# A change to a kernel

A Trainium2 kernel in raw Bass. Each change is traced through the code before it is run; then its result is given, and at the end why.

## The inputs

From the reference program:

~~~python
kernel_name = 'mk_flamingo_gated_d1_seqx_r2_5f55a1'
~~~

The reference program's inputs, by name, type and shape:

~~~text
x: float32 [8, 512, 512]
ctx_1024: float32 [8, 512, 512]
g_xattn: float32 [1]
g_ffn: float32 [1]
L0_xattn_wqg: float32 [512]
L0_xattn_bqg: float32 [512]
L0_xattn_wkg: float32 [512]
L0_xattn_bkg: float32 [512]
L0_xattn_wvg: float32 [512]
L0_xattn_bvg: float32 [512]
L0_xattn_wql: float32 [512]
L0_xattn_bql: float32 [512]
L0_xattn_wkl: float32 [512]
L0_xattn_bkl: float32 [512]
L0_xattn_wvl: float32 [512]
L0_xattn_bvl: float32 [512]
L0_xattn_wp: float32 [512]
L0_xattn_bp: float32 [512]
L0_ffn_w1: float32 [2048, 512]
L0_ffn_b1: float32 [2048]
L0_ffn_w2: float32 [512, 2048]
L0_ffn_b2: float32 [512]
~~~

## The kernel

This version passes the check below. Parts that the changes do not touch are left out, as marked.

~~~python
from contextlib import ExitStack
import concourse.bass as bass
from concourse import mybir
P = 128
F32 = mybir.dt.float32
BF16 = mybir.dt.bfloat16
ALU = mybir.AluOpType
ACT = mybir.ActivationFunctionType
AX = mybir.AxisListType
RMAX = bass.bass_isa.ReduceOp.max
EPS = 1e-5
QP = 127.0
MIN_RANGE = 1e-6
MAGIC = 12582912.0
def gated_xattn_ffn(nc, x, ctx, ctxT, gates, cols, bp, b2, wk, bk_blocks, wk_blocks, bq_rows, w1T, w2T, out):
    B, N, D = x.shape
    HID = w1T.shape[1]
    NH = D // P
    NT = N // P
    KH = HID // P
    T = B * NT
    SCALE = float(D) ** -0.5
    PIECES = 8
    PW = NH * HID // PIECES
    SLOTS = 3
    CH = 4
    CW = KH // CH * N
    SPILLED = B - SLOTS
    MAXIMA = B * CH - 2 + 2 * KH // CH
    HEAD = P + 1
# ... lines 31 to 36 left out
    spill = nc.dram_tensor("spilled_hidden", (SPILLED * CH, P, CW), F32, kind="Internal").ap()
    with ExitStack() as es:
        def sb(name, shape, dt):
            return es.enter_context(nc.sbuf_tensor(name, shape, dt))
        def sem(name):
            return es.enter_context(nc.semaphore(name))
        X = sb("X", [P, B, NT, D], F32)
# ... lines 44 to 46 left out
        mid = sb("mid", [P, 3072], F32)
        ident = sb("ident", [P, P], F32)
# ... lines 49 to 57 left out
        half = sb("half", [P, T], F32)
# ... lines 59 to 66 left out
        Z = sb("Z", [P, 2 * NH], F32)
# ... lines 68 to 82 left out
        def cut(n):
            place[0] += n
            assert place[0] <= 2 * CH * CW
            return flat[:, place[0] - n:place[0]]
# ... lines 87 to 110 left out
        b2t = mid[:, 0:512]
        hq = w1q[:, :].rearrange("p (c k n) -> p c k n", c=CH, n=N)
        WQ, BQ, WV, BV = \
            [[colv[:, (4 * g + c) * NH:(4 * g + c + 1) * NH] for g in range(2)] for c in range(4)]
        WP = colv[:, 8 * NH:9 * NH]
        B1 = colv[:, 9 * NH:9 * NH + KH]
        PS = es.enter_context(nc.psum_tensor("PS", [P, 8, 512], F32))
        psG = PS[:, 0:2, 0:2 * HEAD].rearrange("p a (h e) -> p a h e", h=2)
        psR = PS[:, 0:2, :].rearrange("p a (h e) -> p (a h) e", e=P)
        psT = PS[:, 2:4, :].rearrange("p a (h e) -> p (a h) e", e=P)
        psK = PS[0:40, 4, :]
        psA = PS[0:8, 4, 0:P]
        psC = PS[:, 4, :]
        def out_bank(b, i):
            return (5, 6, 7, b - (B - 2) if isinstance(b, int) and b >= B - 2 else 2)[i]
        H_BANK = [0, 1, 2, 3, 6, 7]
        def hidden_bank(s, h):
            return H_BANK[(KH * s + h) % len(H_BANK)]
        assert KH * SLOTS % len(H_BANK) == 0
        psX = PS[:, 4:6, :].bitcast(BF16).rearrange("p a (k n) -> p (a k) n", n=N)
        cols_in, gates_in, wk_in, bp_in, blocks_in, b2_in = (sem(n) for n in
            ("cols_in", "gates_in", "wk_in", "bp_in", "blocks_in", "b2_in"))
# ... lines 133 to 156 left out
        w1_step, w1y_done, w1q_done = (sem(n) for n in ("w1_step", "w1y_done", "w1q_done"))
        w1_all, w2_all, x_all, h_all = (sem(n) for n in ("w1_all", "w2_all", "x_all", "h_all"))
        w2_step, w2y_done, w2q_done = (sem(n) for n in ("w2_step", "w2y_done", "w2q_done"))
        xs_step, xs_pow, scales = (sem(n) for n in ("xs_step", "xs_pow", "scales"))
        y_done, xq_done, xT_done, xqT_done = (sem(n) for n in ("y_done", "xq_done", "xT_done", "xqT_done"))
# ... lines 162 to 164 left out
        hs_step, hscale = sem("hs_step"), sem("hscale")
        b2_done, xb_done, hy_done, hq_done = (sem(n) for n in ("b2_done", "xb_done", "hy_done", "hq_done"))
# ... lines 167 to 169 left out
        def loads(b, s):
            return (b - s) * 8 + 16
        def squared(b):
            return q_sb.rearrange("p i h d -> p i (h d)") if isinstance(b, int) and b == B - 1 else sq_sb
        def on(b):
            return not isinstance(b, int) or 0 <= b < B
        def wait(eng, semaphore, n):
            if not isinstance(n, int) or n > 0:
                eng.wait_ge(semaphore, n)
        def steps(eng, body):
            for b in range(-2, 2):
                body(b, b % 2)
            with eng.Fori(0, (B - 4) // 2) as j:
                for s in range(2):
                    body(2 * j + 2 + s, s)
            for b in range(B - 2, B + 2):
                body(b, b % 2)
        def groups(eng, body):
            with eng.Fori(0, B // SLOTS) as j:
                for s in range(SLOTS):
                    body(SLOTS * j + s, s, j, False)
            for g in range(B // SLOTS * SLOTS, B):
                body(g, g % SLOTS, g // SLOTS, g == B - 1)
        def positions(eng, body):
            with eng.Fori(0, 2) as j:
                for k in range(SLOTS):
                    body(SLOTS * j + k, j * -SPILLED + (SPILLED + k), (SPILLED + k) % SLOTS, j,
                         j if k % 2 == 0 else j * -1 + 1)
            for p in range(2 * SLOTS, B):
                body(p, (p + SPILLED) % B, (p + SPILLED) % SLOTS, p // SLOTS, p % 2)
        def out_parts(p, i):
            return [(0, D // 2), (D // 2, D // 2)] if isinstance(p, int) and (p, i) == (B - 1, NT - 1) else [(0, D)]
        block = es.enter_context(nc.Block())
        @block.sync
        def _(sp):
            def load_x(b, s):
                wait(sp, bn_done, 4 * (b - 1))
                sp.dma_start(X[:, b, :, :], x_v[b]).then_inc(x_in[s], 16)
            def load_k(b, s):
                wait(sp, ks_step, 3 * (b - 1))
                wait(sp, g_done, b - 1)
                sp.dma_start(k_sb[s][:, :, :, 0:P],
                             ctx_v[b].rearrange("p i (h e) -> p i h e", h=NH)).then_inc(k_in[s], 16)
            def load_cT(b, s):
                wait(sp, o_done, 4 * (b - 1))
                sp.dma_start(cT_sb[s], ctxT[b]).then_inc(cT_in[s], 16)
            def load_w2(q):
                sp.wait_ge(w1q_done, q + 1)
                sp.dma_start(w_stage[:, bass.ds(q * PW, PW)].rearrange("p (k n) -> p k n", n=D),
                             w2_v[q]).then_inc(w2_in[2 * q // PIECES], 16)
            sp.dma_start(X[:, 0, 0:2, :], x_v[0][:, 0:2, :]).then_inc(first_in, 16)
            sp.dma_start(X[:, 0, 2:4, :], x_v[0][:, 2:4, :]).then_inc(x_in[0], 16)
            sp.dma_start(colv[:, :], cols).then_inc(cols_in, 16)
            sp.dma_start(tg[:, :], gates.to_broadcast([P, 2])).then_inc(gates_in, 16)
            sp.dma_start(wk_rows.rearrange("p j e -> p (j e)"), wk.to_broadcast([P, 2 * D])).then_inc(wk_in, 16)
            load_k(0, 0)
            sp.dma_start(bpt, bp.to_broadcast([P, D])).then_inc(bp_in, 16)
            sp.wait_ge(zeroed, 3)
            sp.dma_start(Rh[0:8, :], bk_blocks).then_inc(blocks_in, 16)
# ... lines 229 to 232 left out
            def load_w1(k):
                sp.dma_start(w_stage.rearrange("p (k a n) -> p k a n", k=NH, n=PW)[:, k], w1_v[:, k]).then_inc(w1_in[k], 16)
# ... lines 235 to 282 left out
        def _(pool):
# ... lines 284 to 295 left out
            for s in range(2):
                nc.gpsimd.memset(k_sb[s][:, :, :, P:HEAD], 1.0).then_inc(consts, 1)
            pool.wait_ge(zeroed, 5)
            nc.gpsimd.memset(own[0:4, 0:1], 1.0).then_inc(consts, 1)
            nc.gpsimd.memset(own[0:4, 1:2], 0.0).then_inc(consts, 1)
            nc.gpsimd.affine_select(out=ident[:, :], in_=ident[:, :], compare_op=ALU.not_equal, fill=1.0, base=0,
                                    pattern=[[-1, P]], channel_multiplier=1).then_inc(ident_ready, 1)
            def diagonals(b):
                wait(pool, t_done, b)
                pool.wait_ge(rw_done, b + 1)
                nc.gpsimd.tensor_tensor(pfence[:, :], half[:, 0:1], half[:, 0:1], ALU.add).then_inc(fence_done, 1)
                for j in range(2 * NH):
                    nc.gpsimd.tensor_scalar(dg_sb[:, j, :], ident[:, :], rw[:, j:j + 1], 1.0,
                                            ALU.mult, ALU.mult).then_inc(dg_done, 1)
            def add_row(b):
                pool.wait_ge(csb_done, b + 1)
                for i in range(NT // 2 if isinstance(b, int) and b == B - 1 else 0, NT):
                    nc.gpsimd.tensor_tensor(X[:, b, i, :], X[:, b, i, :], c_sb, ALU.add).then_inc(xc_done, 1)
            def rstd_x(b):
                pool.wait_ge(ln1_done, 2 * b + 2)
                wait(pool, q_done, 4 * b)
                wait(pool, fence_done, b - 1)
                nc.gpsimd.tensor_tensor(rstd1[:, :], ve1[:, :], half[:, 0:NT], ALU.pow).then_inc(pow_done, 1)
                pool.wait_ge(pow_done, b + 1)
                nc.gpsimd.tensor_tensor(nmr1[:, :], nmean1[:, :], rstd1[:, :], ALU.mult).then_inc(nmr_done, 1)
            def key_sum(b, s):
                pool.wait_ge(k_in[s], loads(b, s))
                wait(pool, sk_done, b)
                k = k_sb[s]
                nc.gpsimd.tensor_tensor(ksum, k[:, 0, :, 0:P], k[:, 1, :, 0:P], ALU.add).then_inc(ks_step, 1)
                for i in range(2, NT):
                    pool.wait_ge(ks_step, 3 * b + i - 1)
                    nc.gpsimd.tensor_tensor(ksum, ksum, k[:, i, :, 0:P], ALU.add).then_inc(ks_step, 1)
            def rstd_out(b):
                pool.wait_ge(ve_done, b + 1)
                nc.gpsimd.tensor_tensor(rstd[:, bass.ds(4 * b, 4)], ssq[:, bass.ds(4 * b, 4)], half[:, 0:4],
                                        ALU.pow).then_inc(rstd_done, 1)
            def step(b, s):
                if on(b) and not (isinstance(b, int) and b == B - 1):
                    diagonals(b)
                if on(b + 2):
                    rstd_x(b + 2)
                if on(b - 1):
                    add_row(b - 1)
                if on(b + 2):
                    key_sum(b + 2, s)
                if isinstance(b, int) and b == 1:
                    pool.wait_ge(w1_step, 5)
                    nc.gpsimd.partition_all_reduce(W1ALL, W1MAX, P, RMAX).then_inc(w1_all, 1)
                if on(b - 2):
                    rstd_out(b - 2)
            pool.wait_ge(consts, 4)
            pool.wait_ge(ident_ready, 1)
            steps(pool, step)
            pool.wait_ge(xs_step, 3)
            nc.gpsimd.partition_all_reduce(XALL, XMAX, P, RMAX).then_inc(x_all, 1)
            pool.wait_ge(x_all, 1)
            nc.gpsimd.tensor_tensor(XROOT, XALL, PHALF, ALU.pow).then_inc(xs_pow, 1)
            pool.wait_ge(w2_step, 5)
            nc.gpsimd.partition_all_reduce(W2ALL, W2MAX, P, RMAX).then_inc(w2_all, 1)
            pool.wait_ge(w2_step, 7)
            pool.wait_ge(mxd_done, B)
            for n, q in enumerate((3, 2, 0, 1)):
                w = w_stage[:, q * CW:(q + 1) * CW]
                nc.gpsimd.tensor_scalar(w, w, ISW2, MAGIC, ALU.mult, ALU.add).then_inc(w2y_done, 1)
                pool.wait_ge(w2y_done, n + 1)
                nc.gpsimd.tensor_scalar(w2q[:, q * CW:(q + 1) * CW], w, -MAGIC, 1.0,
                                        ALU.add, ALU.mult).then_inc(w2q_done, 1)
            pool.wait_ge(hs_step, 1)
            nc.gpsimd.partition_all_reduce(HALL, HMAX, P, RMAX).then_inc(h_all, 1)
            pool.wait_ge(b2_done, 1)
            def position(p, g, s, turn, par):
                xg = X[:, g, :, :]
                nc.gpsimd.tensor_tensor(xg, xg, b2t.rearrange("p (i d) -> p i d", i=1).to_broadcast([P, NT, D]),
                                        ALU.add).then_inc(xb_done, 1)
            positions(pool, position)
        @block.scalar
        def _(act):
            act.wait_ge(gates_in, 16)
            nc.scalar.activation(tg[:, :], tg[:, :], ACT.Tanh).then_inc(tanh_ready, 1)
            def squares(b):
                if not (isinstance(b, int) and b == B - 1):
                    wait(act, mxd_done, b)
                for i in range(NT):
                    act.wait_ge(nm_done, 4 * b + i + 1)
                    nc.scalar.activation(squared(b)[:, i, :], X[:, b, i, :], ACT.Square,
                                         bias=nmean[:, bass.ds(4 * b + i, 1)],
                                         accum_out=ssq[:, bass.ds(4 * b + i, 1)]).then_inc(sq_done, 1)
            def quantise_w1(q):
                w = w_stage[:, bass.ds(q * PW, PW)]
                nc.scalar.activation(w, w, ACT.Copy, scale=ISW1, bias=MAGIC).then_inc(w1y_done, 1)
                act.wait_ge(w1y_done, q + 1)
                nc.scalar.activation(w1q[:, bass.ds(q * PW, PW)], w, ACT.Copy, bias=-MAGIC).then_inc(w1q_done, 1)
            def weights_out(b):
                wait(act, c_done, b)
                wait(act, m_done, 4 * b)
                act.wait_ge(t_done, b + 1)
                nc.scalar.activation(Tn_sb[:, 0:NH, :], psT[:, 0:NH, :], ACT.Copy).then_inc(tn_done, 1)
            def local_out(b, s):
                wait(act, o_done, 4 * (b - 1))
                last = isinstance(b, int) and b == B - 1
                if last:
                    nc.scalar.activation(Tn_sb[:, NH:, :], psT[:, NH:, :], ACT.Copy).then_inc(tn_done, 1)
                for h in range(NH):
                    nc.scalar.activation(M_sb[s][:, h, :], psT[:, NH + h, :], ACT.Copy,
                                         scale=WV[1][:, h:h + 1]).then_inc(tl_done, 1)
                if not last:
                    nc.scalar.activation(Tn_sb[:, NH:, :], psT[:, NH:, :], ACT.Copy).then_inc(tn_done, 1)
            def left_rows(b):
                act.wait_ge(aT_done, b + 1)
                wait(act, r_done, b)
                for g in range(2):
                    nc.scalar.activation(L_sb[0:8, g, :], psA, ACT.Copy, scale=own[0:8, g:g + 1]).then_inc(L_done, 1)
            def normalise(b):
                act.wait_ge(nmr_done, b + 1)
                wait(act, g_done, b)
                for i in range(NT):
                    nc.scalar.activation(q_sb[:, i].rearrange("p h d -> p (h d)"), X[:, b, i, :], ACT.Identity,
                                         scale=rstd1[:, i:i + 1], bias=nmr1[:, i:i + 1]).then_inc(q_done, 1)
            def constant_row(b):
                wait(act, xc_done, 4 * b)
                act.wait_ge(c_done, b + 1)
                nc.scalar.activation(c_sb, psC, ACT.Copy).then_inc(csb_done, 1)
            def exponentials(b):
                wait(act, t_done, b)
                wait(act, rz_done, b)
                act.wait_ge(nb_done, b + 1)
                for j in range(2 * NH):
                    nc.scalar.activation(E_sb[:, j, :], S_sb[:, j, :], ACT.Exp, scale=SCALE, bias=nb[:, j:j + 1],
                                         accum_out=Z[:, j:j + 1]).then_inc(exp_done, 1)
            def step(b, s):
# ... lines 427 to 438 left out
                    exponentials(b + 1)
                if isinstance(b, int) and b == B - 1:
                    quantise_w1(b - 2)
                if on(b) and not (isinstance(b, int) and b == B - 2):
                    constant_row(b)
                if isinstance(b, int) and b == 1:
                    act.wait_ge(w1_step, 7)
                if on(b - 2) and not (isinstance(b, int) and b >= B - 1):
                    quantise_w1(b - 2)
                if isinstance(b, int) and b == B + 1:
                    quantise_w1(PIECES - 2)
                    quantise_w1(PIECES - 1)
            steps(act, step)
            act.wait_ge(t_done, B)
            act.wait_ge(scales, 1)
            def group(g, s, turn, last):
                act.wait_ge(spilled[s], 16 * CH * turn + 1)
                for h in range(KH):
                    c = h // (KH // CH)
                    if h == 0:
                        act.wait_ge(hm_done, turn * (CH * SLOTS) + 1)
                    if s == 2 and h == 0:
                        act.wait_ge(w2q_done, 4)
                    act.wait_ge(h_done, KH * g + h + 1)
                    nc.scalar.activation(ring[:, s * CH + c, (h % CH) * N:(h % CH + 1) * N], PS[:, hidden_bank(s, h), :], ACT.Gelu,
                                         scale=S1, bias=bias1[:, h:h + 1]).then_inc(gelu_done, 1)
            groups(act, group)
            act.wait_ge(h_done, KH * B)
            act.dma_start(b2t, b2.to_broadcast([P, D])).then_inc(b2_in, 16)
            act.wait_ge(hscale, 1)
            for k in range(KH // CH):
                r = ring[:, (SPILLED % SLOTS) * CH, k * N:(k + 1) * N]
                nc.scalar.activation(r, r, ACT.Copy, scale=ISH, bias=MAGIC).then_inc(hy_done, 1)
            def chunk(s, turn, c):
                act.wait_ge(back_in[s][c], 16 * turn + 1)
                r = ring[:, s * CH + c, :]
                nc.scalar.activation(r, r, ACT.Copy, scale=ISH, bias=MAGIC).then_inc(hy_done, KH // CH)
            def position(p, g, s, turn, par):
                for c in range(1, CH):
                    chunk(s, turn, c)
                if not (isinstance(p, int) and p == B - 1):
                    n = (s + 1) % SLOTS
                    chunk(n, turn + (1 if n == SPILLED % SLOTS else 0), 0)
            positions(act, position)
        @block.vector
        def _(dve):
            V = nc.vector
            dve.sem_inc(out_done, 2 * NT)
            def statistics(b, s):
                if isinstance(b, int) and b == 0:
                    dve.wait_ge(first_in, 16)
                else:
                    dve.wait_ge(x_in[s], loads(b, s))
                for i in range(NT):
                    if isinstance(b, int) and b == 0 and i == 2:
                        dve.wait_ge(x_in[s], loads(b, s))
                    V.bn_stats(st[:, i, :], X[:, b, i, :]).then_inc(bn_done, 1)
            def moments(b, part):
                if part == 0:
                    wait(dve, nmr_done, b)
                    dve.wait_ge(bn_done, 4 * b + 4)
                    V.tensor_tensor(ln[:, 0], st[:, :, 1], st[:, :, 4], ALU.add).then_inc(ln_step, 1)
                    V.tensor_tensor(ln[:, 1], st[:, :, 1], st[:, :, 4], ALU.subtract).then_inc(ln_step, 1)
                    V.tensor_tensor(ln[:, 2], st[:, :, 2], st[:, :, 5], ALU.add).then_inc(ln_step, 1)
# ... lines 503 to 511 left out
            def key_rows(b):
                dve.wait_ge(sk_done, b + 1)
                wait(dve, r_done, b)
                V.tensor_tensor(Rh[32:40, :], PS[32:40, 4, :], wkm[32:40, :], ALU.mult).then_inc(rh_done, 1)
            def columns(b, part):
                if part == 0:
                    dve.wait_ge(g_done, b + 1)
                    wait(dve, aT_done, b)
                    for g in range(2):
                        V.tensor_tensor(acol[:, NH * g:NH * g + NH].rearrange("p (a h) -> p a h", a=2),
                                        psG[:, :, :, P], WQ[g].rearrange("p (a h) -> p a h", a=2),
                                        ALU.mult).then_inc(a_step, 1)
                else:
                    dve.wait_ge(a_step, 3 * b + 2)
                    V.tensor_tensor(acol[:, :], acol[:, :], nbq[:, :], ALU.add).then_inc(a_step, 1)
            def products(b):
                wait(dve, exp_done, 8 * b)
                for g in range(2):
                    V.tensor_tensor(S_sb[:, NH * g:NH * g + NH, :].rearrange("p (a h) e -> p a h e", a=2),
                                    psG[:, :, :, 0:P],
                                    W2o[:, NH * g:NH * g + NH, :].rearrange("p (a h) e -> p a h e", a=2),
                                    ALU.mult).then_inc(gw_done, 1)
            def scores(b):
                dve.wait_ge(r_done, b + 1)
                dve.wait_ge(gw_done, 3 * b + 2)
                V.tensor_copy(fence[:, :], nbq[:, 0:1]).then_inc(gw_done, 1)
                for j in range(2 * NH):
                    V.tensor_tensor_reduce(S_sb[:, j, :], S_sb[:, j, :], psR[:, j, :], 1.0, -3.0e38, ALU.add, ALU.max,
                                           mx[:, j:j + 1]).then_inc(s_done, 1)
                dve.wait_ge(s_done, 8 * b + 8)
                V.tensor_scalar(nb[:, :], mx[:, :], -SCALE, None, ALU.mult).then_inc(nb_done, 1)
            def largest_square(b):
                if isinstance(b, int) and b == B - 1:
                    for i in range(NT):
                        dve.wait_ge(sq_done, 4 * b + i + 1)
                        mm = V.tensor_reduce(mxd[:, 4 * b + i:4 * b + i + 1], squared(b)[:, i, :], AX.X, ALU.max)
                    mm.then_inc(mxd_done, 1)
                else:
                    dve.wait_ge(sq_done, 4 * b + 4)
                    V.tensor_reduce(mxd[:, bass.ds(4 * b, 4)], sq_sb, AX.X, ALU.max).then_inc(mxd_done, 1)
                V.tensor_scalar(ssq[:, bass.ds(4 * b, 4)], ssq[:, bass.ds(4 * b, 4)], 1.0 / D, EPS,
                                ALU.mult, ALU.add).then_inc(ve_done, 1)
            def w1_max(k):
                dve.wait_ge(w1_in[k], 16)
                V.tensor_reduce(w1max4[:, k:k + 1], w_stage[:, k * HID:(k + 1) * HID], AX.X, ALU.max,
                                apply_absolute_value=True).then_inc(w1_step, 1)
                if k == NH - 1:
                    dve.wait_ge(w1_step, 4)
                    V.tensor_reduce(W1MAX, w1max4, AX.X, ALU.max).then_inc(w1_step, 1)
            def w1_scale():
                dve.wait_ge(w1_all, 1)
                V.tensor_scalar(SW1, W1ALL, MIN_RANGE, 1.0 / QP, ALU.max, ALU.mult).then_inc(w1_step, 1)
                dve.wait_ge(w1_step, 6)
                V.reciprocal(ISW1, SW1).then_inc(w1_step, 1)
            def w2_max(k):
                dve.wait_ge(w2_in[k // 2], 16 * PIECES // 2)
                V.tensor_reduce(w2max4[:, k:k + 1], w_stage[:, k * CW:(k + 1) * CW], AX.X, ALU.max,
                                apply_absolute_value=True).then_inc(w2_step, 1)
            def weights(b):
                dve.wait_ge(exp_done, 8 * b + 8)
                V.reciprocal(rZ[:, :], Z[:, :]).then_inc(rz_done, 1)
                wait(dve, dg_done, 8 * b)
                dve.wait_ge(rz_done, b + 1)
                V.tensor_tensor(rw[:, :], rZ[:, :], wp2[:, :], ALU.mult).then_inc(rw_done, 1)
                if on(b - 2):
                    means(b - 2)
            def last_diagonals(b):
                dve.wait_ge(t_done, b)
                dve.wait_ge(rw_done, b + 1)
                for j in range(2 * NH):
                    V.tensor_scalar(dg_sb[:, j, :], ident[:, :], rw[:, j:j + 1], None, ALU.mult).then_inc(dg_done, 1)
            def last_rows(b):
                dve.wait_ge(csb_done, b + 1)
                for i in range(NT // 2):
                    V.tensor_tensor(X[:, b, i, :], X[:, b, i, :], c_sb, ALU.add).then_inc(row_done, 1)
            def add_product(b, tiles):
                for i in tiles:
# ... lines 589 to 595 left out
                    V.scalar_tensor_tensor(X[:, b, i, :], PS[:, out_bank(b, i), :], 1.0, X[:, b, i, :], ALU.mult, ALU.add,
                                           accum_out=sums[:, bass.ds(4 * b + i, 1)]).then_inc(x2_done, 1)
                    if isinstance(b, int) and b == B - 1:
                        dve.wait_ge(x2_done, 4 * b + i + 1)
                        V.tensor_scalar(nmean[:, 4 * b + i:4 * b + i + 1], sums[:, 4 * b + i:4 * b + i + 1],
                                        -1.0 / D, None, ALU.mult).then_inc(nm_done, 1)
            def means(b):
                dve.wait_ge(x2_done, 4 * b + 4)
                V.tensor_scalar(nmean[:, bass.ds(4 * b, 4)], sums[:, bass.ds(4 * b, 4)],
                                -1.0 / D, None, ALU.mult).then_inc(nm_done, 4)
            def value_weights(b, s):
                dve.wait_ge(tn_done, 2 * b + 2)
                dve.wait_ge(tl_done, NH * b + NH)
                for h in range(NH):
                    V.scalar_tensor_tensor(M_sb[s][:, h, :], Tn_sb[:, h, :], WV[0][:, h:h + 1], M_sb[s][:, h, :],
                                           ALU.mult, ALU.add).then_inc(m_done, 1)
            def weight_constants():
                dve.wait_ge(cols_in, 16)
# ... lines 614 to 683 left out
            dve.wait_ge(ve_done, B)
            V.reciprocal(sums[:, :], ssq[:, :]).then_inc(xs_step, 1)
            dve.wait_ge(mxd_done, B)
            dve.wait_ge(xs_step, 1)
            V.tensor_tensor(mxd[:, :], mxd[:, :], sums[:, :], ALU.mult).then_inc(xs_step, 1)
            dve.wait_ge(xs_step, 2)
            V.tensor_reduce(XMAX, mxd[:, :], AX.X, ALU.max).then_inc(xs_step, 1)
            dve.wait_ge(xs_pow, 1)
            dve.wait_ge(rstd_done, B)
            V.tensor_scalar(SX, XROOT, MIN_RANGE, 1.0 / QP, ALU.max, ALU.mult).then_inc(xs_step, 1)
            dve.wait_ge(xs_step, 4)
            V.reciprocal(ISX, SX).then_inc(xs_step, 1)
            V.tensor_tensor(S1, SX, SW1, ALU.mult).then_inc(xs_step, 1)
            dve.wait_ge(xs_step, 6)
            V.tensor_scalar(rstd[:, :], rstd[:, :], ISX, None, ALU.mult).then_inc(xs_step, 1)
            V.tensor_scalar(bias1[:, :], B1, S1, None, ALU.mult).then_inc(scales, 1)
            def quantise_x(g, s, turn):
                dve.wait_ge(spilled[s], 16 * CH * turn + 1)
                if s == 2:
                    dve.wait_ge(w2q_done, 2)
                dve.wait_ge(xs_step, 7)
                yt = ring[:, s * CH + 3, :].rearrange("p (i d) -> p i d", i=NT)
                xq = ring[:, s * CH + 2, 0:CW // 2].bitcast(BF16)
                def to_integers(i):
                    dve.wait_ge(y_done, 4 * g + i + 1)
                    V.tensor_scalar(xq[:, i * D:(i + 1) * D], yt[:, i, :], MAGIC, MAGIC, ALU.add,
                                    ALU.subtract).then_inc(xq_done, 1)
                first = isinstance(g, int) and g == 0
                for i in range(NT):
                    V.tensor_scalar(yt[:, i, :], X[:, g, i, :],
                                    nmean[:, bass.ds(4 * g + i, 1)], rstd[:, bass.ds(4 * g + i, 1)],
                                    ALU.add, ALU.mult).then_inc(y_done, 1)
                    if first and i > 0:
                        to_integers(i - 1)
                if first:
                    to_integers(NT - 1)
                else:
                    dve.wait_ge(y_done, 4 * g + 4)
                    V.tensor_scalar(xq, yt.rearrange("p i d -> p (i d)"), MAGIC, MAGIC, ALU.add,
                                    ALU.subtract).then_inc(xq_done, 4)
            def evacuate(g, s):
                dve.wait_ge(xT_done, g + 1)
                for n in range(2):
                    V.tensor_copy(xqT[:, s, 2 * n:2 * n + 2], psX[:, 2 * n:2 * n + 2]).then_inc(xqT_done, 1)
            def group_max(g, s, c):
                if isinstance(g, int) and g == B - 1 and c >= CH - 2:
                    for k in range(KH // CH):
                        n = (c - (CH - 2)) * (KH // CH) + k
                        dve.wait_ge(gelu_done, KH * B - 2 * KH // CH + n + 1 + len(H_BANK))
                        V.tensor_reduce(hmax[:, B * CH - 2 + n:B * CH - 1 + n],
                                        ring[:, s * CH + c, k * N:(k + 1) * N], AX.X, ALU.max,
                                        apply_absolute_value=True).then_inc(hm_done, 1)
                    return
                dve.wait_ge(gelu_done, KH * g + (c + 1) * KH // CH + len(H_BANK))
                V.tensor_reduce(hmax[:, bass.ds(CH * g + c, 1)], ring[:, s * CH + c, :], AX.X, ALU.max,
                                apply_absolute_value=True).then_inc(hm_done, 1)
            quantise_x(0, 0, 0)
            evacuate(0, 0)
            for k in range(1, CH):
                w2_max(k)
            dve.wait_ge(w2_step, 4)
            V.tensor_reduce(W2MAX, w2max4, AX.X, ALU.max).then_inc(w2_step, 1)
            dve.wait_ge(w2_all, 1)
            V.tensor_scalar(SW2, W2ALL, MIN_RANGE, 1.0 / QP, ALU.max, ALU.mult).then_inc(w2_step, 1)
            dve.wait_ge(w2_step, 6)
            V.reciprocal(ISW2, SW2).then_inc(w2_step, 1)
            def group(g, s, turn, last):
                if not last:
                    quantise_x(g + 1, (s + 1) % SLOTS, turn + (s + 1) // SLOTS)
                group_max(g, s, 0)
                group_max(g, s, 1)
                if not last:
                    evacuate(g + 1, (s + 1) % SLOTS)
                group_max(g, s, 2)
                group_max(g, s, 3)
            groups(dve, group)
            dve.wait_ge(hm_done, MAXIMA + 1)
            V.tensor_reduce(HMAX, hmax[:, :], AX.X, ALU.max).then_inc(hs_step, 1)
            dve.wait_ge(h_all, 1)
            V.tensor_scalar(SH, HALL, MIN_RANGE, 1.0 / QP, ALU.max, ALU.mult).then_inc(hs_step, 1)
            dve.wait_ge(hs_step, 2)
            V.reciprocal(ISH, SH).then_inc(hscale, 1)
            V.scalar_tensor_tensor(S2, SH, SW2, tg[:, 1:2], ALU.mult, ALU.mult).then_inc(hs_step, 1)
            def finish(p, g, par):
                dve.wait_ge(xb_done, p + 1)
                for i in range(NT):
                    dve.wait_ge(product_done, NT * p + i + 2)
                    for a, n in out_parts(p, i):
                        xi = X[:, g, i, a:a + n]
                        V.scalar_tensor_tensor(xi, PS[:, par * NT + i, a:a + n], S2, xi,
                                               ALU.mult, ALU.add).then_inc(out_done, 1)
            def chunk(p, s, c):
                dve.wait_ge(hy_done, KH * p + (c + 1) * KH // CH)
                if c < CH - 1:
                    dve.wait_ge(hq_used[c], p + 1)
                else:
                    dve.wait_ge(product_done, NT * p + 1)
                V.tensor_scalar(hq[:, c].rearrange("p k n -> p (k n)"), ring[:, s * CH + c, :], MAGIC, None,
                                ALU.subtract).then_inc(hq_done, KH // CH)
            for k in range(KH // CH):
                dve.wait_ge(hy_done, k + 1)
                V.tensor_scalar(hq[:, 0, k], ring[:, (SPILLED % SLOTS) * CH, k * N:(k + 1) * N], MAGIC, None,
                                ALU.subtract).then_inc(hq_done, 1)
            for c in range(1, CH - 1):
                chunk(0, SPILLED % SLOTS, c)
            dve.wait_ge(hs_step, 3)
            dve.wait_ge(b2_in, 16)
            V.tensor_scalar(b2t, b2t, S2, None, ALU.mult).then_inc(b2_done, 1)
            def position(p, g, s, turn, par):
                chunk(p, s, CH - 1)
                if not (isinstance(p, int) and p == B - 1):
                    for c in range(CH - 1):
                        chunk(p + 1, (s + 1) % SLOTS, c)
                finish(p, g, par)
            positions(dve, position)
        @block.tensor
        def _(pe):
            def keep_warm(n, bank=2):
                for _ in range(n):
                    nc.tensor.matmul(PS[:, bank, 0:P], ident[:, :], ident[:, :], start=True, stop=True)
            pe.wait_ge(ident_ready, 1)
            keep_warm(8)
            pe.wait_ge(bn_done, 4)
            keep_warm(4)
            pe.wait_ge(pow_done, 1)
            keep_warm(4)
            for i in range(NT - 1):
                pe.wait_ge(q_done, i + 1)
                keep_warm(3)
            def gram(b, s):
                pe.wait_ge(k_in[s], loads(b, s))
                if isinstance(b, int) and b == 1:
                    for n in range(2, 8, 2):
                        pe.wait_ge(s_done, n)
                        keep_warm(2)
                wait(pe, s_done, 8 * b)
                pe.wait_ge(q_done, 4 * b + 4)
                for h in range(NH):
                    for i in range(NT):
                        mm = nc.tensor.matmul(psG[:, h // 2, h % 2, :], q_sb[:, i, h, :], k_sb[s][:, i, h, :],
                                              start=(i == 0), stop=(i == NT - 1))
                mm.then_inc(g_done, 1)
            def key_sums(b):
                wait(pe, csb_done, b - 1)
                pe.wait_ge(ks_step, 3 * b + 3)
                nc.tensor.matmul(psK, sel, ksum.rearrange("p h e -> p (h e)"), start=True, stop=True).then_inc(sk_done, 1)
            def normalised(b):
                pe.wait_ge(dg_done, 8 * b + 8)
                wait(pe, tn_done, 2 * b)
                wait(pe, x2_done, 4 * (b - 1))
                for j in range(2 * NH):
                    mm = nc.tensor.matmul(psT[:, j, :], E_sb[:, j, :], dg_sb[:, j, :], start=True, stop=True)
                mm.then_inc(t_done, 1)
            def turn_columns(b):
                if isinstance(b, int) and b == 0:
                    pe.wait_ge(setup, 1)
                    pe.wait_ge(blocks_in, 64)
                    for n in range(3):
                        pe.wait_ge(a_step, n + 1)
                        keep_warm(1 + n)
                pe.wait_ge(rh_done, b + 1)
                pe.wait_ge(a_step, 3 * b + 3)
                nc.tensor.transpose(psA, acol[:, :], ident[:, :]).then_inc(aT_done, 1)
            def rank_terms(b):
                if isinstance(b, int) and b == 0:
                    pe.wait_ge(L_done, 1)
                    keep_warm(3)
                pe.wait_ge(L_done, 2 * b + 2)
                pe.wait_ge(gw_done, 3 * b + 2)
                for g in range(2):
                    mm = nc.tensor.matmul(PS[:, g, :], L_sb[0:40, g, :], Rh[0:40, :],
                                          start=True, stop=True)
                mm.then_inc(r_done, 1)
            def constant_row(b):
                pe.wait_ge(tn_done, 2 * b + 2)
                for h in range(NH):
                    c = psC[:, h * P:(h + 1) * P]
                    nc.tensor.matmul(c, ones[0:1, :], bpt[0:1, h * P:(h + 1) * P], start=True, stop=False)
                    for g in range(2):
                        mm = nc.tensor.matmul(c, bvb[:, NH * g + h, :], Tn_sb[:, NH * g + h, :],
                                              start=False, stop=(g == 1))
                mm.then_inc(c_done, 1)
            def value_product(b, s, tiles):
                pe.wait_ge(cT_in[s], loads(b, s))
                pe.wait_ge(m_done, 4 * b + 4)
                for i in tiles:
                    if i == 0:
                        wait(pe, x2_done, 4 * b)
                    if i == 3 and out_bank(b, 3) == 2:
                        pe.wait_ge(tn_done, 2 * (b + 1) + 1)
                    elif i == 3:
                        pe.wait_ge(s_done, 8 * B)
                    for h in range(NH):
                        mm = nc.tensor.matmul(PS[:, out_bank(b, i), h * P:(h + 1) * P], cT_sb[s][:, h, i, :], M_sb[s][:, h, :],
                                              start=True, stop=True)
                    mm.then_inc(o_done, 1)
            def step(b, s):
# ... lines 881 to 899 left out
                if on(b - 1):
                    value_product(b - 1, 1 - s, range(1, 2))
                if early:
                    constant_row(b)
                if on(b - 1):
                    value_product(b - 1, 1 - s, range(2, NT))
                if on(b) and not early:
                    constant_row(b)
            steps(pe, step)
            def transposes(g, s):
                pe.wait_ge(xqT_done, 2 * g + 1)
                xq = ring[:, s * CH + 2, 0:CW // 2].bitcast(BF16).rearrange("p (i k d) -> p i k d", i=NT, k=NH)
                for i in range(NT):
                    pe.wait_ge(xq_done, 4 * g + i + 1)
                    for k in range(NH):
                        mm = nc.tensor.transpose(psX[:, k, i * P:(i + 1) * P], xq[:, i, k, :], identb[:, :])
                mm.then_inc(xT_done, 1)
# ... lines 917 to 920 left out
                keep_warm(3)
            pe.wait_ge(rstd_done, B - 1)
            keep_warm(4)
            pe.wait_ge(mxd_done, B)
            keep_warm(4)
            pe.wait_ge(xs_step, 3)
            keep_warm(4)
            pe.wait_ge(x_all, 1)
            keep_warm(4)
            pe.wait_ge(xs_step, 7)
            keep_warm(3)
            transposes(0, 0)
            pe.wait_ge(w1q_done, PIECES)
            def group(g, s, turn, last):
                for h in range(KH):
                    if h == 3 * KH // 4 and not last:
                        transposes(g + 1, (s + 1) % SLOTS)
                    pe.wait_ge(gelu_done, KH * g + h + 1)
                    for k in range(NH):
                        if h == 0 and k % 2 == 0:
                            pe.wait_ge(xqT_done, 2 * g + 2 + k // 2)
                        mm = nc.tensor.matmul(PS[:, hidden_bank(s, h), :], w1v[:, k, h * P:(h + 1) * P], xqT[:, s, k, :],
                                              start=(k == 0), stop=(k == NH - 1))
                    mm.then_inc(h_done, 1)
# ... lines 945 to 947 left out
            for k in range(KH // CH):
                pe.wait_ge(gelu_done, KH * B - KH // CH + k + 1 + len(H_BANK))
                keep_warm(2, 4)
            for n in range(KH // CH):
                pe.wait_ge(hm_done, MAXIMA - KH // CH + n + 2)
                keep_warm(2, 4)
            pe.wait_ge(h_all, 1)
            keep_warm(4, 4)
            pe.wait_ge(hscale, 1)
            keep_warm(3, 4)
            def position(p, g, s, turn, par):
                pe.wait_ge(out_done, NT * (p + 1))
                for c in range(CH):
                    pairs = [(k, i) for k in range(KH // CH) for i in range(NT)]
                    if c == CH - 1:
                        pairs = [(k, i) for i in range(NT) for k in range(KH // CH)]
                    for k, i in pairs:
                        kk = c * (KH // CH) + k
                        if i == 0:
                            pe.wait_ge(hq_done, KH * p + kk + 1)
                        mm = nc.tensor.matmul(PS[:, par * NT + i, :], hq[:, c, k, i * P:(i + 1) * P], w2v[:, kk, :],
                                              start=(kk == 0), stop=(kk == KH - 1))
                        if kk == KH - 1:
                            mm.then_inc(product_done, 1)
                    if c < CH - 1:
                        mm.then_inc(hq_used[c], 1)
            positions(pe, position)
_OUT = ((8, 512, 512), "float32")
def kernel(**inputs):
# ... lines 977 to 981 left out
    B, N, D = v["x"].shape
    NH = D // P
    def vec(n):
        return v["L0_xattn_" + n]
    def col(a):
        return a.reshape(-1, P).T
    def blocks(a, c):
        m = np.zeros((2 * NH, NH, P), np.float32)
        for g, w in enumerate((a, c)):
            for h in range(NH):
                m[NH * g + h, h, :] = w.reshape(NH, P)[h]
        return m.reshape(2 * NH, D)
# ... lines 994 to 1011 left out
    args = [nc.dram_tensor(n, a.shape, mb.dt.from_np(a.dtype), kind="ExternalInput").ap() for n, a in arrays.items()]
    args.append(nc.dram_tensor("out_0", _OUT[0], mb.dt.from_np(np.dtype(_OUT[1])), kind="ExternalOutput").ap())
# ... lines 1014 to 1017 left out
~~~

## The check

Each version is built for the chip and then run in the instruction-level simulator with its race detector on. The run must end, and the outputs must be finite and agree with the reference within bounds. A version can fail by a data race, a semaphore race, a deadlock, NaN or inf, wrong values, a read of memory that it has not written, or a refusal by the build. The simulator fills memory that was never written with NaN and refuses most reads of bytes that still belong to an earlier tile.

## Change 1, to the kernel above

~~~diff
--- before.py
+++ after.py
@@ -7,7 +7,6 @@
 ALU = mybir.AluOpType
 ACT = mybir.ActivationFunctionType
 AX = mybir.AxisListType
-RMAX = bass.bass_isa.ReduceOp.max
 EPS = 1e-5
 QP = 127.0
 MIN_RANGE = 1e-6
@@ -121,6 +120,8 @@
         psK = PS[0:40, 4, :]
         psA = PS[0:8, 4, 0:P]
         psC = PS[:, 4, :]
+        def spread(bank):
+            return PS[:, bank, 0:P]
         def out_bank(b, i):
             return (5, 6, 7, b - (B - 2) if isinstance(b, int) and b >= B - 2 else 2)[i]
         H_BANK = [0, 1, 2, 3, 6, 7]
@@ -185,17 +186,10 @@
             for b in range(B - 2, B + 2):
                 body(b, b % 2)
         def groups(eng, body):
-            with eng.Fori(0, B // SLOTS) as j:
-                for s in range(SLOTS):
-                    body(SLOTS * j + s, s, j, False)
-            for g in range(B // SLOTS * SLOTS, B):
+            for g in range(B):
                 body(g, g % SLOTS, g // SLOTS, g == B - 1)
         def positions(eng, body):
-            with eng.Fori(0, 2) as j:
-                for k in range(SLOTS):
-                    body(SLOTS * j + k, j * -SPILLED + (SPILLED + k), (SPILLED + k) % SLOTS, j,
-                         j if k % 2 == 0 else j * -1 + 1)
-            for p in range(2 * SLOTS, B):
+            for p in range(B):
                 body(p, (p + SPILLED) % B, (p + SPILLED) % SLOTS, p // SLOTS, p % 2)
         def out_parts(p, i):
             return [(0, D // 2), (D // 2, D // 2)] if isinstance(p, int) and (p, i) == (B - 1, NT - 1) else [(0, D)]
@@ -339,21 +333,14 @@
                     add_row(b - 1)
                 if on(b + 2):
                     key_sum(b + 2, s)
-                if isinstance(b, int) and b == 1:
-                    pool.wait_ge(w1_step, 5)
-                    nc.gpsimd.partition_all_reduce(W1ALL, W1MAX, P, RMAX).then_inc(w1_all, 1)
                 if on(b - 2):
                     rstd_out(b - 2)
             pool.wait_ge(consts, 4)
             pool.wait_ge(ident_ready, 1)
             steps(pool, step)
-            pool.wait_ge(xs_step, 3)
-            nc.gpsimd.partition_all_reduce(XALL, XMAX, P, RMAX).then_inc(x_all, 1)
-            pool.wait_ge(x_all, 1)
+            pool.wait_ge(xs_step, 4)
             nc.gpsimd.tensor_tensor(XROOT, XALL, PHALF, ALU.pow).then_inc(xs_pow, 1)
-            pool.wait_ge(w2_step, 5)
-            nc.gpsimd.partition_all_reduce(W2ALL, W2MAX, P, RMAX).then_inc(w2_all, 1)
-            pool.wait_ge(w2_step, 7)
+            pool.wait_ge(w2_step, 8)
             pool.wait_ge(mxd_done, B)
             for n, q in enumerate((3, 2, 0, 1)):
                 w = w_stage[:, q * CW:(q + 1) * CW]
@@ -361,14 +348,6 @@
                 pool.wait_ge(w2y_done, n + 1)
                 nc.gpsimd.tensor_scalar(w2q[:, q * CW:(q + 1) * CW], w, -MAGIC, 1.0,
                                         ALU.add, ALU.mult).then_inc(w2q_done, 1)
-            pool.wait_ge(hs_step, 1)
-            nc.gpsimd.partition_all_reduce(HALL, HMAX, P, RMAX).then_inc(h_all, 1)
-            pool.wait_ge(b2_done, 1)
-            def position(p, g, s, turn, par):
-                xg = X[:, g, :, :]
-                nc.gpsimd.tensor_tensor(xg, xg, b2t.rearrange("p (i d) -> p i d", i=1).to_broadcast([P, NT, D]),
-                                        ALU.add).then_inc(xb_done, 1)
-            positions(pool, position)
         @block.scalar
         def _(act):
             act.wait_ge(gates_in, 16)
@@ -442,13 +421,14 @@
                 if on(b) and not (isinstance(b, int) and b == B - 2):
                     constant_row(b)
                 if isinstance(b, int) and b == 1:
-                    act.wait_ge(w1_step, 7)
+                    act.wait_ge(w1_step, 8)
                 if on(b - 2) and not (isinstance(b, int) and b >= B - 1):
                     quantise_w1(b - 2)
                 if isinstance(b, int) and b == B + 1:
                     quantise_w1(PIECES - 2)
                     quantise_w1(PIECES - 1)
             steps(act, step)
+            nc.scalar.preload_act_table(ACT.Gelu)
             act.wait_ge(t_done, B)
             act.wait_ge(scales, 1)
             def group(g, s, turn, last):
@@ -560,8 +540,10 @@
                     V.tensor_reduce(W1MAX, w1max4, AX.X, ALU.max).then_inc(w1_step, 1)
             def w1_scale():
                 dve.wait_ge(w1_all, 1)
+                V.tensor_reduce(W1ALL, spread(4), AX.X, ALU.max).then_inc(w1_step, 1)
+                dve.wait_ge(w1_step, 6)
                 V.tensor_scalar(SW1, W1ALL, MIN_RANGE, 1.0 / QP, ALU.max, ALU.mult).then_inc(w1_step, 1)
-                dve.wait_ge(w1_step, 6)
+                dve.wait_ge(w1_step, 7)
                 V.reciprocal(ISW1, SW1).then_inc(w1_step, 1)
             def w2_max(k):
                 dve.wait_ge(w2_in[k // 2], 16 * PIECES // 2)
@@ -688,20 +670,22 @@
             V.tensor_tensor(mxd[:, :], mxd[:, :], sums[:, :], ALU.mult).then_inc(xs_step, 1)
             dve.wait_ge(xs_step, 2)
             V.tensor_reduce(XMAX, mxd[:, :], AX.X, ALU.max).then_inc(xs_step, 1)
+            dve.wait_ge(x_all, 1)
+            V.tensor_reduce(XALL, spread(3), AX.X, ALU.max).then_inc(xs_step, 1)
             dve.wait_ge(xs_pow, 1)
             dve.wait_ge(rstd_done, B)
             V.tensor_scalar(SX, XROOT, MIN_RANGE, 1.0 / QP, ALU.max, ALU.mult).then_inc(xs_step, 1)
-            dve.wait_ge(xs_step, 4)
+            dve.wait_ge(xs_step, 5)
             V.reciprocal(ISX, SX).then_inc(xs_step, 1)
             V.tensor_tensor(S1, SX, SW1, ALU.mult).then_inc(xs_step, 1)
-            dve.wait_ge(xs_step, 6)
+            dve.wait_ge(xs_step, 7)
             V.tensor_scalar(rstd[:, :], rstd[:, :], ISX, None, ALU.mult).then_inc(xs_step, 1)
             V.tensor_scalar(bias1[:, :], B1, S1, None, ALU.mult).then_inc(scales, 1)
             def quantise_x(g, s, turn):
                 dve.wait_ge(spilled[s], 16 * CH * turn + 1)
                 if s == 2:
                     dve.wait_ge(w2q_done, 2)
-                dve.wait_ge(xs_step, 7)
+                dve.wait_ge(xs_step, 8)
                 yt = ring[:, s * CH + 3, :].rearrange("p (i d) -> p i d", i=NT)
                 xq = ring[:, s * CH + 2, 0:CW // 2].bitcast(BF16)
                 def to_integers(i):
@@ -744,8 +728,10 @@
             dve.wait_ge(w2_step, 4)
             V.tensor_reduce(W2MAX, w2max4, AX.X, ALU.max).then_inc(w2_step, 1)
             dve.wait_ge(w2_all, 1)
+            V.tensor_reduce(W2ALL, spread(4), AX.X, ALU.max).then_inc(w2_step, 1)
+            dve.wait_ge(w2_step, 6)
             V.tensor_scalar(SW2, W2ALL, MIN_RANGE, 1.0 / QP, ALU.max, ALU.mult).then_inc(w2_step, 1)
-            dve.wait_ge(w2_step, 6)
+            dve.wait_ge(w2_step, 7)
             V.reciprocal(ISW2, SW2).then_inc(w2_step, 1)
             def group(g, s, turn, last):
                 if not last:
@@ -760,12 +746,14 @@
             dve.wait_ge(hm_done, MAXIMA + 1)
             V.tensor_reduce(HMAX, hmax[:, :], AX.X, ALU.max).then_inc(hs_step, 1)
             dve.wait_ge(h_all, 1)
+            V.tensor_reduce(HALL, spread(5), AX.X, ALU.max).then_inc(hs_step, 1)
+            dve.wait_ge(hs_step, 2)
             V.tensor_scalar(SH, HALL, MIN_RANGE, 1.0 / QP, ALU.max, ALU.mult).then_inc(hs_step, 1)
-            dve.wait_ge(hs_step, 2)
+            dve.wait_ge(hs_step, 3)
             V.reciprocal(ISH, SH).then_inc(hscale, 1)
             V.scalar_tensor_tensor(S2, SH, SW2, tg[:, 1:2], ALU.mult, ALU.mult).then_inc(hs_step, 1)
             def finish(p, g, par):
-                dve.wait_ge(xb_done, p + 1)
+                dve.wait_ge(xb_done, 2 * p + 2)
                 for i in range(NT):
                     dve.wait_ge(product_done, NT * p + i + 2)
                     for a, n in out_parts(p, i):
@@ -786,15 +774,25 @@
                                 ALU.subtract).then_inc(hq_done, 1)
             for c in range(1, CH - 1):
                 chunk(0, SPILLED % SLOTS, c)
-            dve.wait_ge(hs_step, 3)
+            dve.wait_ge(hs_step, 4)
             dve.wait_ge(b2_in, 16)
             V.tensor_scalar(b2t, b2t, S2, None, ALU.mult).then_inc(b2_done, 1)
+            def add_bias(g, half):
+                xg = X[:, g, 2 * half:2 * half + 2, :]
+                V.tensor_tensor(xg, xg, b2t.rearrange("p (i d) -> p i d", i=1).to_broadcast([P, 2, D]),
+                                ALU.add).then_inc(xb_done, 1)
             def position(p, g, s, turn, par):
                 chunk(p, s, CH - 1)
                 if not (isinstance(p, int) and p == B - 1):
                     for c in range(CH - 1):
+                        if c < 2:
+                            add_bias(g, c)
                         chunk(p + 1, (s + 1) % SLOTS, c)
+                else:
+                    add_bias(g, 0)
+                    add_bias(g, 1)
                 finish(p, g, par)
+            dve.wait_ge(b2_done, 1)
             positions(dve, position)
         @block.tensor
         def _(pe):
@@ -810,6 +808,8 @@
             for i in range(NT - 1):
                 pe.wait_ge(q_done, i + 1)
                 keep_warm(3)
+            def across(bank, column):
+                return nc.tensor.transpose(spread(bank), column.to_broadcast([P, P]), ident[:, :])
             def gram(b, s):
                 pe.wait_ge(k_in[s], loads(b, s))
                 if isinstance(b, int) and b == 1:
@@ -903,6 +903,10 @@
                     constant_row(b)
                 if on(b - 1):
                     value_product(b - 1, 1 - s, range(2, NT))
+                if isinstance(b, int) and b == 1:
+                    pe.wait_ge(w1_step, 5)
+                    across(4, W1MAX).then_inc(w1_all, 1)
+                    pe.wait_ge(w1_step, 6)
                 if on(b) and not early:
                     constant_row(b)
             steps(pe, step)
@@ -924,16 +928,23 @@
             pe.wait_ge(mxd_done, B)
             keep_warm(4)
             pe.wait_ge(xs_step, 3)
+            across(3, XMAX).then_inc(x_all, 1)
+            keep_warm(3)
+            pe.wait_ge(xs_step, 4)
             keep_warm(4)
-            pe.wait_ge(x_all, 1)
-            keep_warm(4)
-            pe.wait_ge(xs_step, 7)
+            pe.wait_ge(xs_step, 8)
             keep_warm(3)
             transposes(0, 0)
             pe.wait_ge(w1q_done, PIECES)
             def group(g, s, turn, last):
                 for h in range(KH):
+                    if g == 0 and h == KH // 2:
+                        pe.wait_ge(xqT_done, 3)
+                        pe.wait_ge(w2_step, 5)
+                        across(4, W2MAX).then_inc(w2_all, 1)
                     if h == 3 * KH // 4 and not last:
+                        if g == 0:
+                            pe.wait_ge(w2_step, 6)
                         transposes(g + 1, (s + 1) % SLOTS)
                     pe.wait_ge(gelu_done, KH * g + h + 1)
                     for k in range(NH):
@@ -951,7 +962,8 @@
             for n in range(KH // CH):
                 pe.wait_ge(hm_done, MAXIMA - KH // CH + n + 2)
                 keep_warm(2, 4)
-            pe.wait_ge(h_all, 1)
+            pe.wait_ge(hs_step, 1)
+            across(5, HMAX).then_inc(h_all, 1)
             keep_warm(4, 4)
             pe.wait_ge(hscale, 1)
             keep_warm(3, 4)
~~~

### Trace

1. The hunks in order.
- `RMAX` goes, and `spread(bank)` = PS[:, bank, 0:128] appears.
- `groups` and `positions` become plain Python loops.
- Pool loses four `partition_all_reduce` calls and the bias add, and its waits become xs_step 4 and w2_step 8.
- ACT waits w1_step 8, and `preload_act_table(ACT.Gelu)` is added.
- DVE gains four reductions from PSUM (W1ALL bank 4, XALL bank 3, W2ALL bank 4, HALL bank 5), shifted counts on w1_step, xs_step, w2_step and hs_step, and `add_bias` with two xb_done increments per position.
- PE gains `across` at four places (banks 4, 3, 4, 5), with waits on w1_step, xs_step, w2_step, xqT_done and hs_step.

2. Do the unrolled loops give the same indices? B=8, SLOTS=3, SPILLED=5, KH=16. Old groups ran g=0..5 with s=g%3 and turn=g//3, then 6 and 7; the new loop gives the same values. Old positions with j=0 gave g=5,6,7, slots 2,0,1, parities 0,1,0. The new formula gives (p+5)%8=5,6,7, (p+5)%3=2,0,1, p%2=0,1,0. With j=1, old g was 0,1,2, slots 2,0,1, parities 1,0,1; new p=3,4,5 gives the same. The `isinstance(g, int) and g == B - 1` tests fire only at 7, as before. In `quantise_x`, `first` is true only for g=0, and that call stood outside the loop. Nothing shifts.

3. Does `across` compute the right value? The Trainium skill's TensorE page gives out = in.T @ identity. With in[k,m]=col[k] for every m, out[m,n]=col[n], so each partition holds all 128 maxima and a reduction along X gives the global one. Output and input are fp32, as in the `turn_columns` transpose. Each row is 128 fp32 = 512 bytes, inside one bank. The stationary operand is a [P,1] column with step 0, whose partitions come from dim 0. DVE reads one PSUM input, which is legal. `ident` is ready through `pe.wait_ge(ident_ready, 1)`.

4. w1 counts. `w1_max` gives 1..4 and W1MAX 5; W1ALL is now 6, SW1 7, ISW1 8. DVE waits 6 before SW1 and 7 before ISW1, and ACT waits 8. All increments come from DVE.

5. Is bank 4 free at `across(4, W1MAX)` in step 1? Its other users in these steps are psK (read by DVE `key_rows`), psA (ACT `left_rows`) and psC (ACT `constant_row`). `turn_columns` waits rh_done and `rank_terms` waits L_done 2b+2, so on PE the psK and psA readers are finished once `rank_terms` has passed. `key_sums(2)` waits csb_done 1, which covers psC of batch 0. These calls sit in left-out PE `step` lines. The schedule implies rank terms of b+1 in step b, since ACT runs `exponentials(b + 1)` there. Just before `across`, `value_product(0, ..., range(2, NT))` at i=3 waits tn_done 3, a further ordering with ACT. psC of batch 1 is not written yet, unless `early` holds at b=1; ACT skips its usual place only for b=B-2, so `early` appears to belong there. After `across`, `pe.wait_ge(w1_step, 6)` holds `constant_row(1)` until DVE has read.

6. Could step 1 lock up? PE now waits for w1_step 5 and 6 before `constant_row(1)`. ACT's `constant_row(1)` waits c_done 2, then w1_step 8. A cycle needs DVE, before `w1_scale`, to wait on csb_done 2 or on PE work of step 2. The DVE `step` and the SP loads of w1 are left out. In the old code ACT already stood at w1_step 7 at the end of step 1, so DVE reached `w1_scale` without later ACT work. Only the interval around `constant_row(1)` is new. Printed consumers of csb_done are `add_row(1)` on Pool, in Pool step 2, and `last_rows`, for the last batch. No printed line makes a cycle; the order itself remains unseen.

7. x counts. XMAX is 3, XALL 4, SX 5, ISX 6, S1 7, rstd 8. Waits: Pool 4 before reading XALL, DVE 5 before ISX and S1, 7 before rstd and bias1, 8 in `quantise_x` and on PE. Consistent. Bank 3 held only psT of batch 7: `value_product(7)` waits m_done 32, and DVE's `value_weights(7)` waits tn_done 16 and tl_done 32, so ACT's reads are done. `keep_warm(3)` writes bank 2 while DVE reads 3, so no collision. The next PE use of bank 3 is after `pe.wait_ge(xs_step, 4)`. DVE waits x_all, and PE needs mxd_done 8, rstd_done 7 and xs_step 3, all available earlier.

8. w2 counts. W2MAX 5, W2ALL 6, SW2 7, ISW2 8; DVE waits 6 and 7, Pool 8. Does DVE, parked at w2_all before its groups, starve PE ahead of h=8? gelu_done carries a head start of 6 (`+ len(H_BANK)`), so h=6 needs the first Gelu and h=7 the second. ACT in group 0 needs hm_done 1, covered by the same kind of offset, since MAXIMA + 1 is the full count. Nothing there comes from DVE's groups. At h=8 PE waits xqT_done 3: the value at which `evacuate(0)` is complete, as the h=0, k=2 wait 2g+3 shows. That evacuation precedes `w2_max(1)` to `w2_max(3)` on DVE. w2_in needs w1q_done, already 8 on PE. So PE proceeds.

9. Is bank 4 protected there? evacuate(0) has read psX, and hidden banks are 0,1,2,3,6,7. The next writer is `transposes(1, 1)` at h=12, behind `pe.wait_ge(w2_step, 6)` for g==0. PE h=8..11 needs only Gelus 3..6, which need h_done. No race and no cycle.

10. h counts. HMAX 1, HALL 2, SH 3, S2 4. DVE waits 2, 3, then 4 before scaling b2t. PE waits hs_step 1 and writes bank 5. The last reader of psX was evacuate(7), passed by PE's xqT_done 17 in group 7. The warm matmuls around it use bank 4. The first position writing bank 5 is p=1, after hscale, which DVE raises after reading HALL.

11. Bias move. Position p issues `add_bias(g, 0)` and `add_bias(g, 1)`: tiles 0,1 and 2,3, xb_done 2p+1 and 2p+2. `finish` waits 2p+2: 2 at p=0, 8 at p=3, 16 at p=7 through the else branch. b2t is fenced by `dve.wait_ge(b2_done, 1)`. X[:, g] was last read by `quantise_x` on DVE and last written before statistics that were waited for. The operands are SBUF fp32, both [P,2,512]. The argument name `half` hides the tile only inside the function. Pool no longer touches X here, and output stays gated by out_done.

12. `preload_act_table` has no data operand. Later ACT functions are Gelu and Copy, and the ScalarE page puts cheap functions such as copy in every set. Whether the builder offers the call is not visible; it alters no values. The four removed reductions were the only printed users of RMAX. The left-out lines of `kernel` and `weight_constants` are not touched.

13. Weighing. No fault appeared in the counts, banks or values. The riskiest new access is `across(4, W1MAX)` in step 1, closed after it by `pe.wait_ge(w1_step, 6)` and before it by the L_done wait in `rank_terms`. The residual risks are the unseen DVE order around `w1_scale` and the new builder call. The forecast is a pass.

Verdict before the run: it passes the check (chance of passing: 80 in 100).

### Result

The version passed the check. It also gave the right result on a Trainium2 chip.

## Why change 1 passed

A near version failed with a data race:

~~~text
RaceCondition: Single-core race (core 0)
READ(mid) without proper synchronization with prior op WRITE(mid) which is DVE instruction #556, but this READ is only synchronized with DVE instructions through #549.
Prior Instruction I-2400 : DVE TensorScalarPtr wait:S[b2_in]>=16 out=[dt.float32@mid_set:[[3072, 128], [1, 512]]] in=[dt.float32@mid_set:[[3072, 128], [1, 512]], dt.float32@sc_set+18:[[24, 128], [1, 1]]] op0=AluOpType.mult reverse0=False op1=AluOpType.bypass reverse1=False apply_transpose=False is_tensor_scalar_addr=False is_scalar_tensor_tensor=False is_tensor_tensor_scan=False negate_second_output=False  update:S[b2_done]++1
[cut]
~~~

From that version to this one:

~~~diff
--- before.py
+++ after.py
@@ -190,9 +190,5 @@
                 body(g, g % SLOTS, g // SLOTS, g == B - 1)
         def positions(eng, body):
-            with eng.Fori(0, 2) as j:
-                for k in range(SLOTS):
-                    body(SLOTS * j + k, j * -SPILLED + (SPILLED + k), (SPILLED + k) % SLOTS, j,
-                         j if k % 2 == 0 else j * -1 + 1)
-            for p in range(2 * SLOTS, B):
+            for p in range(B):
                 body(p, (p + SPILLED) % B, (p + SPILLED) % SLOTS, p // SLOTS, p % 2)
         def out_parts(p, i):
@@ -788,6 +784,4 @@
             def position(p, g, s, turn, par):
                 chunk(p, s, CH - 1)
-                if isinstance(p, int) and p == 0:
-                    dve.wait_ge(b2_done, 1)
                 if not (isinstance(p, int) and p == B - 1):
                     for c in range(CH - 1):
@@ -799,4 +793,5 @@
                     add_bias(g, 1)
                 finish(p, g, par)
+            dve.wait_ge(b2_done, 1)
             positions(dve, position)
         @block.tensor
~~~

Moving the bias add from Pool to DVE makes DVE both the writer and the reader of `b2t`, which is `mid[:, 0:512]`. `V.tensor_scalar(b2t, b2t, S2, None, ALU.mult).then_inc(b2_done, 1)` writes it, and `add_bias` reads it after only `chunk(0, …, CH - 1)`. The passing kernel protected its Pool reader with `pool.wait_ge(b2_done, 1)`. Here `dve.wait_ge(b2_done, 1)` stands before `positions(dve, position)`, so it is always emitted.

In the near version the wait sat inside `position`, under `isinstance(p, int) and p == 0`. There `positions` opened with `eng.Fori(0, 2)`, so p was the loop expression `SLOTS * j + k`. The only int values were 6 and 7, and the wait was never emitted. The message names the write as DVE #556, updating `b2_done`, and says the read of `mid` is ordered only through #549. The reader is cut off; it is likely the first `add_bias`.

That program order on DVE does not order a write before a read is borne out by the repair, which adds only a DVE wait on DVE's own semaphore besides unrolling the loop. The Trainium skill's VectorE page agrees: its DRAIN does not make a same-engine read-after-write safe.

The new transposes hold by their own waits, such as `pe.wait_ge(w1_step, 6)` before bank 4 is rewritten.

The trace in hindsight. The forecast was right. Step 11 decided it, quoting `dve.wait_ge(b2_done, 1)` as the fence on `b2t`. It gave this one sentence, and step 13 ranked `across(4, W1MAX)` as riskier. Step 2 compared the loop indices but did not mention that p becomes an int at every trip. One statement in step 6 is false: its list of printed consumers of csb_done leaves out `key_sums` on PE, which has `wait(pe, csb_done, b - 1)`, so `key_sums(3)` waits for csb_done 2. Step 5 had used that same wait for batch 2. The run ended, so the omission did not hide a deadlock.

Steps 5 and 6 rested on the left-out `step` lines for the order of rank terms, the place of `early` and DVE's path to `w1_scale`. Step 8 took the head starts of gelu_done and hm_done from counts, since the lines that raise them are not printed. Step 12 left `preload_act_table` open. The result settles in the simulator that these neither hang nor race, and that the builder accepts the call. The chip run is separate evidence of a right result.

To carry over. When an operation moves onto the engine that writes its operand, check that a wait on the writer's semaphore is really emitted before the read. A wait guarded by `isinstance(p, int) and p == 0` vanishes when a `Fori` loop supplies p as a loop expression.
